# A change to a kernel

A Trainium2 kernel in raw Bass. Each change is traced through the code before it is run; then its result is given, and at the end why.

## The inputs

From the reference program:

~~~python
kernel_name = 'mk_gnn_preln_d2_gnn_r8_27dfb2'
~~~

The reference program's inputs, by name, type and shape:

~~~text
x: float32 [6250, 512]
src: int32 [100000]
dst: int32 [100000]
L0_gnn_W_src: float32 [512, 512]
L0_gnn_b_src: float32 [512]
L0_gnn_W_dst: float32 [512, 512]
L0_gnn_b_dst: float32 [512]
L0_gnn_W_val: float32 [512, 512]
L0_gnn_b_val: float32 [512]
L0_gnn_attn_l: float32 [8, 64]
L0_gnn_attn_r: float32 [8, 64]
L1_gnn_W1: float32 [512, 512]
L1_gnn_b1: float32 [512]
L1_gnn_W2: float32 [512, 512]
L1_gnn_b2: float32 [512]
~~~

## The kernel

This version passes the check below. Parts that the changes do not touch are left out, as marked.

~~~python
import numpy as np
import concourse.bass as bass
from concourse import mybir
from contextlib import ExitStack
F32 = mybir.dt.float32
BF16 = mybir.dt.bfloat16
F16 = mybir.dt.float16
I32 = mybir.dt.int32
ALU = mybir.AluOpType
ACT = mybir.ActivationFunctionType
AX = mybir.AxisListType
ds = bass.ds
P = 128
N, E, D, H = 6250, 100000, 512, 8
F = D // H
KC = D // P
TILES = -(-N // P)
NP = TILES * P
LAST = N - (TILES - 1) * P
J = -(-E // P)
EP = J * P
SLOTS = 8
BANKS = 4
AW = D + H
class Cut:
    def __init__(self, chunks):
        self.chunks = chunks
        self.edges = chunks * P
        self.groups = EP // self.edges
        self.slots = SLOTS // chunks
        unroll = 2 * self.slots
        self.steps = -(-(self.groups + TILES - 1) // unroll) * unroll
        self.blocks = -(-self.steps // P)
CUT = Cut(2)
CHUNK_BLOCKS = -(-J // P)
UNITS = J // 2
RING = (6, 8)
SIXTH = -(-2 ** 16 // 6)
GE = CUT.edges
GROUPS = CUT.groups
SP = CUT.steps
XL = 8
OS = 8
EARLY_X1 = 20
LATE_X1 = 16
IDX = 24
PER_IDX = IDX // 2
GPAD = -(-J // IDX) * IDX
LAG = 2
OFFS = 8
MSGS = 3
PAIRS = 3
WB = 12
ROW = 391
ROWS = EP // ROW
SEEK = 7
HALF = 24
XACT = 3
AHEAD = 8
GCOLS = 250
PCOLS = J - GCOLS
PB = -(-PCOLS // P)
Q = 4
ZW = 184
KT = 4
NA = -(-TILES // KT)
EARLY = 16
V1 = 9
V_AT = (V1 + 18, V1 + 25)
EXP_AT = (V1 + 31, V1 + 32)
W_AT = (V1 + 36, V1 + 37, V1 + 37, V1 + 38, V1 + 39, V1 + 39, TILES, TILES)
HT = 4
ER_LOAD = 104
RDEN = 8
XR = 4
SHORT = 3
BIG = 1e38
EPS = 1e-5
SLOPE = 0.2
class Step:
    def __init__(self, k, j, count, inner, turn=None):
        self.k, self.j, self.count, self.inner, self.turn = k, j, count, inner, turn
    def live(self, lag=0):
        return self.inner or 0 <= self.k - lag < self.count
    def past(self, n, lag=0):
        return self.inner or self.k - lag >= n
def pipelined(eng, count, unroll, lag, body, tail=0):
    lo = -(-(lag + unroll) // unroll) * unroll
    hi = lo + (count - tail - lo) // unroll * unroll
    for k in range(lo):
        body(Step(k, k % unroll, count, False, k // unroll))
    if hi > lo:
        with eng.Fori(0, (hi - lo) // unroll) as i:
            for j in range(unroll):
                body(Step(i * unroll + (lo + j), j, count, True, i + lo // unroll))
    for k in range(max(lo, hi), count + lag):
        body(Step(k, k % unroll, count, False, k // unroll))
def build(nc, x, src, dst, W_src, b_src, W_dst, b_dst, W_val, b_val, attn_l, attn_r, W1, b1, W2, b2, out):
    ctx = ExitStack()
    with ctx:
        def sb(name, shape, dt=F32):
            return ctx.enter_context(nc.sbuf_tensor(name, shape, dt))
        def ps(name, shape):
            return ctx.enter_context(nc.psum_tensor(name, shape, F32))
        def sem(name):
            return ctx.enter_context(nc.semaphore(name))
        def dram(name, shape, dt=F32):
            return nc.dram_tensor(name, shape, dt, kind="Internal").ap()
# ... lines 109 to 154 left out
        need_i = sb("need_i", [P, CUT.blocks], I32)
        slotcol_i = [sb(f"slotcol_i_{name}", [P, CUT.blocks], I32) for name in ("gat", "gcn")]
        ends_row = sb("ends_row", [1, UNITS + 1], I32)
# ... lines 158 to 202 left out
        def late_slot(k):
            return 2 * ((UNITS - RING[1] + k % LATE_X1 // 2) % RING[1]) + k % 2
        def x1_early(t):
            return early_x1[:, t, :] if t < 8 else rows[:, t - 8, :] if t < 16 else wmat[:, t - 16, 0:D]
        class Region:
            def __init__(self, ap):
                self.ap, self.at = ap, 0
            def __call__(self, n):
                self.at += n
                assert self.at <= self.ap.shape[1]
                return self.ap[:, self.at - n:self.at]
# ... lines 214 to 253 left out
        def low_blocks():
            whole, rest = divmod(PCOLS, P)
            blocks = [((misc, hist_ps)[lo // BANKS], lo, min(BANKS, whole - lo), P) for lo in range(0, whole, BANKS)]
            return blocks + [(sum_ps[0], whole, 1, rest)] * (rest > 0)
        def ht_out(slot):
            return rows[:, (4, 5, 0, 1)[slot], :]
        def acc(t):
            return big[:, ds(t * AW, D)]
        def first(t):
            return big[:, ds(t * D, D)]
# ... lines 264 to 270 left out
        ends_kept, tabs_kept, tabs_in, chunks_in = map(sem, ("ends_kept", "tabs_kept", "tabs_in", "chunks_in"))
# ... lines 272 to 329 left out
        def slot_total(t, par, per=16):
            return (t - par) * (per // 2) + per
        def all_landed(eng, pair, count):
            for b in range(2):
                n = sum(1 for k in range(count) if k // AHEAD % 2 == b)
                if n:
                    eng.wait_ge(pair[b], 16 * n)
        def all_kept(eng, pair, per=16):
            eng.wait_ge(pair[0], per * ((TILES + 1) // 2))
            eng.wait_ge(pair[1], per * (TILES // 2))
        def all_placed(eng):
            eng.wait_ge(w_placed, 2 * CUT.blocks)
            eng.wait_ge(w_placed_odd, 2 * CUT.blocks)
        waits_passed = {eng: sem(f"waits_passed_{eng}") for eng in ("pool", "dve")}
        def wait_alone(name, eng, which, value):
            eng.wait_ge(which, value)
            eng.sem_inc(waits_passed[name], 1)
        def on_all(vec):
            return vec.rearrange("(a n) -> a n", a=1).broadcast_to([P, D])
# ... lines 349 to 352 left out
        def _(dve):
            def did(ins):
                prep[0] += 1
                ins.then_inc(dve_prep, 1)
                dve.wait_ge(dve_prep, prep[0])
            def issue(ins):
                prep[0] += 1
                ins.then_inc(dve_prep, 1)
            def settle():
                dve.wait_ge(dve_prep, prep[0])
            def turned():
                pe_steps[0] += 1
                dve.wait_ge(pe_prep, pe_steps[0])
# ... lines 366 to 374 left out
            def statistics(chunks):
                for c in chunks:
                    dve.wait_ge(x_in[c], 16)
                    with dve.Fori(0, 2) as i:
                        for n in range(XL // 2):
                            t = i * (XL // 2) + (c * XL + n)
                            dve.bn_stats(stat[:, t, :], first(t)).then_inc(stat_set, 1)
# ... lines 382 to 414 left out
            def find_rows(g):
                at = slice(g * SEEK, (g + 1) * SEEK)
                if rows_counted[0]:
                    dve.wait_ge(counted, rows_counted[0])
                for t in range(at.start, at.stop):
                    issue(dve.tensor_scalar(below[:, t % SEEK, 0:ROWS - 1], hist_ps[:, 0:ROWS - 1], node[:, t:t + 1], None,
                                            ALU.is_lt, ALU.add, accum_out=row_of[:, t:t + 1]))
                settle()
                did(dve.tensor_copy(er_idx[:, at], row_of[:, at]))
                marks[f"rows{g}"] = prep[0]
            def count_in_rows(g):
                dve.wait_ge(seek_in[g % 2], 16 * SEEK * (g // 2 + 1))
                if rows_counted[0]:
                    dve.wait_ge(counted, rows_counted[0])
                rows_counted[0] += SEEK
                for t in range(g * SEEK, (g + 1) * SEEK):
                    dve.tensor_scalar(below[:, t % SEEK, 0:ROW], seek_ring[:, t % (2 * SEEK), :], node[:, t:t + 1], None,
                                      ALU.is_lt, ALU.add, accum_out=in_row[:, t:t + 1]).then_inc(counted, 1)
            def group_rows():
                dve.wait_ge(firsts_in, 32)
                (first_i, last_i), row = g_i, g_row
                counted, summed = first_i.bitcast(F32), last_i.bitcast(F32)
                did(dve.memset(row[:, 0, :], 1e6))
                did(dve.memset(row[:, 1, :], 0.0))
                did(dve.tensor_scalar(first_i, first_i, 7, None, ALU.arith_shift_right))
                did(dve.tensor_scalar(last_i, last_i, 7, None, ALU.arith_shift_right))
                did(dve.tensor_copy(row[:, 1, 0:GROUPS], first_i))
                did(dve.tensor_copy(row[:, 0, 0:GROUPS], last_i))
                did(dve.scalar_tensor_tensor(counted, row[:, 0, 0:GROUPS], 1.0, row[:, 1, 0:GROUPS], ALU.add, ALU.subtract))
                did(dve.tensor_tensor_scan(summed, ones[0:1, 0:1].to_broadcast([1, GROUPS]), counted, 0.0, ALU.mult, ALU.add))
                did(dve.tensor_tensor(row[:, 0, 0:GROUPS], summed, counted, ALU.subtract))
                did(dve.tensor_copy(first_i, summed))
                marks["ends_of_units"] = prep[0]
                did(dve.tensor_tensor(summed, row[:, 1, 0:GROUPS], row[:, 0, 0:GROUPS], ALU.subtract))
                did(dve.tensor_copy(row[:, 1, 0:1], summed[:, 0:1]))
                did(dve.tensor_tensor(row[:, 1, 1:GROUPS], summed[:, 1:GROUPS], summed[:, 0:GROUPS - 1], ALU.subtract))
            turned()
            for g in range(4):
                find_rows(g)
            statistics(range(HALF // XL, TILES // XL))
            dve.wait_ge(x_in[TILES // XL], 16)
            dve.bn_stats(stat[:, TILES - 1, :], first(TILES - 1)).then_inc(stat_set, 1)
            dve.wait_ge(stat_set, TILES)
            moments(1, slice(HALF, TILES))
            for g in range(2):
                count_in_rows(g)
            for g in range(4, TILES // SEEK):
# ... lines 462 to 467 left out
            for bank, lo in zip(mm, range(0, TILES, D // (2 * H))):
                n = min(D // (2 * H), TILES - lo)
                dve.tensor_tensor(eler[:, lo:lo + n, :], bank[:, 0:n * 2 * H].rearrange("p (t q) -> p t q", q=2 * H),
                                  blr[:, :].unsqueeze(1).to_broadcast([P, n, 2 * H]), ALU.add).then_inc(eler_set, 1)
# ... lines 472 to 475 left out
            def split(at, to):
                as_is = lambda ap: ap[:, 0:whole * KT, :].rearrange("p (a k) h -> p a k h", k=KT)
                parts = el_parts[:, at, :, :, :]
                return ((parts[:, :, :, 0:whole].rearrange("p k h a -> p a k h"), as_is(to)),
                        (parts[:, 0, :, whole], to[:, whole * KT, :]))
# ... lines 481 to 491 left out
            dve.wait_ge(counted, TILES)
            did(dve.scalar_tensor_tensor(small[:, 1, :], row_of, float(ROW), in_row, ALU.mult, ALU.add))
            marks["pos"] = prep[0]
            dve.wait_ge(edges_in, 16)
# ... lines 496 to 501 left out
            did(dve.tensor_tensor(hist[:, :], small[:, 2, :], small[:, 1, :], ALU.subtract))
            did(dve.tensor_scalar(hist[:, :], hist[:, :], 0.0, None, ALU.max))
            marks["hist"] = prep[0]
            did(dve.tensor_copy(small[:, 0, :], node_i[:, :]))
# ... lines 506 to 514 left out
            turned()
            for bank, lo, n, rows_in in low_blocks():
                issue(dve.tensor_copy(low_T[0:rows_in, lo:lo + n, :], bank[0:rows_in, 0:n * P].rearrange("p (b n) -> p b n", n=P)))
            settle()
            marks["low_T"] = prep[0]
            dve.wait_ge(step_of_set, 1)
            blocks = CUT.blocks
            turned()
            did(dve.memset(g_val, 1.0))
            did(dve.tensor_copy(g_first, tr[0][:, 0:blocks]))
            did(dve.tensor_copy(g_val[:, :, 1], tr[0][:, blocks:2 * blocks]))
            for g in range(blocks):
                issue(dve.tensor_scalar(g_from[:, g, :], step_of, g_first[:, g:g + 1], None, ALU.is_ge))
            settle()
            marks["from"] = prep[0]
            turned()
            cols = stepcols[:, :, :]
            did(dve.tensor_copy(cols[:, 0:2, :], tr[1][:, 0:2 * blocks].rearrange("p (b v) -> p v b", v=2)))
            did(dve.tensor_scalar(gidx[:, :], cols[:, 0, :], -1.0, None, ALU.add))
            marks["gidx"] = prep[0]
            did(dve.tensor_copy(need_i[:, :], cols[:, 0, :]))
            did(dve.tensor_scalar(slotcol_i[0][:, :], gidx[:, :], float(SIXTH), None, ALU.mult))
            did(dve.tensor_scalar(slotcol_i[0][:, :], slotcol_i[0][:, :], 16, None, ALU.arith_shift_right))
            did(dve.tensor_copy(cols[:, 4, :], slotcol_i[0][:, :]))
            did(dve.scalar_tensor_tensor(cols[:, 5, :], cols[:, 4, :], -float(RING[0]), cols[:, 0, :], ALU.mult, ALU.add))
            did(dve.tensor_scalar(slotcol_i[0][:, :], cols[:, 5, :], -1.0, float(2 * AW), ALU.add, ALU.mult))
            did(dve.tensor_scalar(slotcol_i[1][:, :], gidx[:, :], RING[1] - 1, None, ALU.bitwise_and))
            did(dve.tensor_scalar(slotcol_i[1][:, :], slotcol_i[1][:, :], float(2 * D), None, ALU.mult))
            did(dve.tensor_tensor(cols[:, 4, :], cols[:, 1, :], stepf[:, 0:blocks], ALU.add))
            did(dve.tensor_scalar(tile0[:, :], cols[:, 4, :], float(P), None, ALU.mult))
            did(dve.tensor_scalar(cols[:, 5, :], cols[:, 4, :], float(TILES - 1), float(AW), ALU.min, ALU.mult))
            marks["slots"] = prep[0]
            turned()
            did(dve.memset(slot_i[0:1, 0:LAG], 0))
            did(dve.tensor_copy(slot_i[0:1, LAG:LAG + blocks * P], mm[0][0:1, 0:blocks * P]))
            marks["slots_out"] = prep[0]
# ... lines 551 to 620 left out
            def scores(at):
                did(dve.tensor_tensor(el[:, at, :], el[:, at, :], top[:, at, :], ALU.add))
                did(dve.scalar_tensor_tensor(el[:, at, :], el[:, at, :], SLOPE, el[:, at, :], ALU.mult, ALU.max))
# ... lines 624 to 646 left out
            for i, (side, b) in enumerate(turns):
# ... lines 648 to 650 left out
                if side == "dst":
                    got = tr[i % 2][:, :].rearrange("p (b c w) -> p b w c", b=2, c=2)
                    for k in range(2):
                        n_w = min(P, SP - (b + k) * P)
                        at = slice((b + k) * P * 2, ((b + k) * P + n_w) * 2)
                        issue(dve.tensor_copy(ndrel[:, at].rearrange("p (w c) -> p w c", c=2), got[:, k, 0:n_w, :]))
                else:
                    n = min(D, J - b * P)
                    issue(dve.tensor_copy(src_group[:, b * P:b * P + n], tr[i % 2][:, 0:n]))
            settle()
# ... lines 661 to 663 left out
            def top_local(h):
                issue(dve.tensor_tensor_scan(top[:, late, h], pen[:, late], el[:, late, h], top[:, PCOLS - 1, h:h + 1],
                                             ALU.add, ALU.max))
            carries(top_local, False)
            marks["top"] = prep[0]
            def back_local(h):
                issue(dve.tensor_tensor_scan(top[:, ::-1, h], pen[:, 1:J + 1][:, ::-1], top[:, ::-1, h], -BIG,
                                             ALU.add, ALU.max))
            carries(back_local, True)
            for half, at in enumerate(halves):
# ... lines 674 to 679 left out
            for b in range(CUT.blocks):
                n_w = min(P, SP - b * P)
                for q in range(4):
                    i = 4 * b + q
# ... lines 684 to 686 left out
                                        tr[0][:, :].rearrange("p (q w) -> p w q", q=4)[:, 0:n_w, :]).then_inc(w_placed, 1)
            all_placed(dve)
            dve.wait_ge(v_sum, TILES)
            did(dve.memset(big[:, scanned:ringed], 0.0))
            def load_offs(k):
                return nc.values_load_multi_w_load_instructions(
                    slot_i[0:1, ds(k, OFFS)], engines=(mybir.EngineType.DVE,), min_val=0,
                    max_val=(TILES - 1) * AW, skip_runtime_bounds_check_because="clamped when the table is made")[1]
            def aggregate_weighted(a):
                offs, need, slot = [None], [None], [None]
                def step(s):
                    if s.j % OFFS == 0:
                        if s.live():
                            _, need[0] = nc.values_load_multi_w_load_instructions(
                                need_row[:, ds(s.turn * WB + s.j // 2, OFFS // 2)],
                                engines=(mybir.EngineType.DVE,), min_val=1, max_val=UNITS)
                            _, slot[0] = nc.values_load_multi_w_load_instructions(
                                slot_row[0][:, ds(s.k, OFFS)], engines=(mybir.EngineType.DVE,), min_val=0,
                                max_val=(RING[0] - 1) * 2 * AW, skip_runtime_bounds_check_because="masked when the table is made")
                        offs[0] = load_offs(s.k)
                    if s.live():
                        weights = w_ps[s.j // WB][:, s.j % WB, :].rearrange("p (c h) -> p c h", c=2)
                        if s.j % WB == 0:
                            dve.wait_ge(w_ps_set, s.turn * 2 + (s.j // WB + 1))
                        if s.j % 2 == 0:
                            dve.wait_ge(a["rows_ready"], need[0][s.j % OFFS // 2])
                        got = rows_wmat[:, ds(slot[0][s.j % OFFS], 2 * AW)].rearrange("p (c n) -> p c n", c=2)
                        dve.tensor_tensor(msgs[:, s.j % MSGS, :, 0:D].rearrange("p c (h f) -> p c h f", f=F),
                                          got[:, :, 0:D].rearrange("p c (h f) -> p c h f", f=F),
                                          weights.unsqueeze(3).to_broadcast([P, 2, H, F]), ALU.mult).then_inc(msg_set, 1)
                    if s.live(LAG):
                        w, bank = s.k - LAG, (s.j - LAG) % PAIRS
                        dve.wait_ge(a["step_sum"], w + 1)
                        if s.past(1, LAG):
                            dve.wait_ge(a["acc_added"], 2 * w)
                        o = offs[0][s.j % OFFS]
                        for half, bank_ps in enumerate((sum_ps[bank], half_ps[bank])):
                            part = big[:, ds(o + half * (AW // 2), AW // 2)]
                            dve.tensor_tensor(part, part, bank_ps[:, 0:AW // 2], ALU.add).then_inc(a["acc_added"], 1)
                pipelined(dve, SP, 2 * WB, LAG, step)
            def aggregate(a):
                offs = [None]
                def step(s):
                    if s.j % OFFS == 0:
                        offs[0] = load_offs(s.k)
                    if s.live(LAG):
                        w, bank = s.k - LAG, (s.j - LAG) % BANKS
                        dve.wait_ge(a["step_sum"], w + 1)
                        if s.past(1, LAG):
                            dve.wait_ge(a["acc_added"], w)
                        o = offs[0][s.j % OFFS]
                        dve.tensor_tensor(big[:, ds(o, D)], big[:, ds(o, D)], sum_ps[bank][:, :], ALU.add).then_inc(a["acc_added"], 1)
                pipelined(dve, SP, OFFS, LAG, step)
            dve.wait_ge(tabs_in, 64)
            dve.wait_ge(big_zeroed, 1)
            aggregate_weighted(agg[0])
            def bank_out(m, s, lag):
                if s.live(lag):
                    t, par = s.k - lag, (s.j - lag) % 2
                    dve.wait_ge(m["turned"], t + 1)
                    if s.past(2, lag):
                        dve.wait_ge(m["summed"], t - 1)
                    dve.tensor_copy(rows[:, 4 + par, :], tr[par][:, :]).then_inc(m["hT_set"], 1)
            dve.wait_ge(bval_in, 16)
            dve.wait_ge(agg[0]["acc_added"], 2 * SP)
            den = big[:, :].rearrange("p (t n) -> p t n", n=AW)[:, :, D:AW]
            def invert(lo, hi, before):
                dve.tensor_scalar(rden[:, lo:hi, :], den[:, lo:hi, :], 1e-16, None, ALU.max).then_inc(rden_set, 1)
                dve.wait_ge(rden_set, before + 1)
                dve.reciprocal(rden[:, lo:hi, :], rden[:, lo:hi, :]).then_inc(rden_set, 1)
                dve.wait_ge(rden_set, before + 2)
            invert(0, RDEN, 0)
            def begin_tile(s):
                t = s.k
                a_t = acc(t).rearrange("p (h f) -> p h f", f=F)
                dve.tensor_tensor(a_t, a_t, rden[:, t, :].unsqueeze(2).to_broadcast([P, H, F]),
                                  ALU.mult).then_inc(xr_scaled, 1)
                dve.wait_ge(xr_in[s.j], (t - s.j) * (16 // XR) + (16 + xr_before[s.j]))
                dve.scalar_tensor_tensor(xr_ring[:, s.j, :], bias[:, :], ind[:, ds(t, 1)], xr_ring[:, s.j, :],
                                         ALU.mult, ALU.add).then_inc(xb_set, 1)
            def tile_moments(t, par):
                wait_alone("dve", dve, x1_set, t + 1)
                dve.bn_stats(x1_stats[:, par, :], acc(t)).then_inc(x1_stat, 1)
                wait_alone("dve", dve, x1_stat, t + 1)
                dve.bn_aggr(mv[:, par, :], x1_stats[:, par, :]).then_inc(x1_var, 1)
            def tile_scale(t, par, reused):
                dve.wait_ge(x1_std, t + 1)
                if reused:
                    dve.wait_ge(mids[0]["h_set"], t - 1)
                dve.reciprocal(rstd[:, par:par + 1], std[:, par:par + 1]).then_inc(x1_rstd, 1)
                dve.wait_ge(x1_rstd, t + 1)
                dve.tensor_scalar(nmr[:, par:par + 1], mv[:, par, 0:1], rstd[:, par:par + 1], -1.0,
                                  ALU.mult, ALU.mult).then_inc(x1_nmr, 1)
# ... lines 780 to 800 left out
            def between(s):
                if s.live():
                    t = s.k
                    dve.scalar_tensor_tensor(acc(t), acc(t), dinv[:, ds(t, 1)], bias[:, :],
                                             ALU.mult, ALU.add).then_inc(mids[1]["y_set"], 1)
                bank_out(mids[1], s, 2)
                if s.live(4):
                    t = s.k - 4
                    dve.wait_ge(mids[1]["seeded"], t + 1)
                    dve.scalar_tensor_tensor(acc(t), b2_row, small[:, 6, ds(t, 1)], acc(t),
                                             ALU.mult, ALU.add).then_inc(b_added, 1)
# ... lines 812 to 815 left out
            def finish(t, x1):
                dve.wait_ge(relu_set, t + 1)
                dve.tensor_tensor(acc(t), acc(t), x1, ALU.add).then_inc(out_set, 1)
# ... lines 819 to 822 left out
            for k in range(TILES - EARLY_X1):
                if k >= LATE_X1 and k % 2 == 0:
                    n = 1 + (k - LATE_X1) // 2
                    dve.wait_ge(x1_in[n], 16 * min(2, TILES - EARLY_X1 - k) + x1_before[n])
                finish(k + EARLY_X1, gcn_ring[:, late_slot(k), :])
        def load_x(eng, c):
            eng.dma_start(big[:, c * XL * D:(c + 1) * XL * D].rearrange("p (t d) -> p t d", d=D),
                          x[c * XL * P:(c + 1) * XL * P, :].rearrange("(t p) d -> p t d", p=P)).then_inc(x_in[c], 16)
        @block.sync
        def _(sp):
# ... lines 833 to 843 left out
            def load_firsts(s):
                with nc.allow_non_contiguous_dma(reason="first and last dst of every group"):
                    sp.dma_start(g_i[s], dst_rows[:, s * (GE - 1):s * (GE - 1) + 1].rearrange(
                        "g e -> e g")).then_inc(firsts_in, 16)
# ... lines 848 to 862 left out
            for t in range(TILES):
# ... lines 864 to 875 left out
                if t == 36:
                    with nc.allow_non_contiguous_dma(reason="single dst at the borders of partitions"):
                        sp.dma_start(edgecols_i[1:P, 0:1], dst_flat[0:P - 1, J - 1:J]).then_inc(borders_in, 16)
                        sp.dma_start(edgecols_i[0:P - 1, 1:2], dst_flat[1:P, 0:1]).then_inc(borders_in, 16)
# ... lines 880 to 895 left out
            by_block = low_tab.rearrange("(b r) n -> r b n", r=P)
            for bank, lo, n, rows_in in low_blocks():
                sp.dma_start(by_block[0:rows_in, lo:lo + n, :], low_T[0:rows_in, lo:lo + n, :]).then_inc(low_kept, 16)
            sp.wait_ge(low_kept, 16 * len(low_blocks()))
            def load_tabs():
                sp.wait_ge(ends_kept, 16)
                sp.wait_ge(tabs_kept, 48)
                sp.dma_start(ends_row[:, 0:UNITS], ends_tab).then_inc(tabs_in, 16)
                for n in range(2):
                    sp.dma_start(slot_row[n], slot_tab[n].rearrange("b p -> (b p)")[0:SP].rearrange(
                        "(a n) -> a n", a=1)).then_inc(tabs_in, 16)
                with nc.allow_non_contiguous_dma(reason="the count of every second step"):
                    sp.dma_start(need_row, need_tab.rearrange("b p -> (b p)")[0:SP].rearrange(
                        "(a n two) -> a n two", a=1, two=2)[:, :, 1]).then_inc(tabs_in, 16)
            def load_idx(at, b):
                sp.dma_start(row_idx[:, b, :], src_group[:, ds(at, IDX)]).then_inc(idx_in[b], 16)
            def load_x1(k):
                done = x1_in[0] if k < LATE_X1 else x1_in[1 + (k - LATE_X1) // 2]
                t = k + EARLY_X1
                sp.dma_start(gcn_ring[:, late_slot(k), :], x1_tab[t * P:(t + 1) * P, :]).then_inc(done, 16)
            def relay(a, done, refill=False):
                units, freed, free = a["units"], a["freed"], [None]
                def step(s):
                    g, u = s.k, s.j % units
                    sp.wait_ge(a["rows_in"][u], s.turn * (2 * PER_IDX // units * 32) + (s.j // units * 32 + 32 + a["rows_before"][u]))
                    sp.sem_inc(a["rows_ready"], 1)
                    if s.j % PER_IDX == 0 and (s.inner or g + PER_IDX < UNITS):
                        load_idx((s.turn * 2 + (s.j // PER_IDX + 1)) * IDX, (s.j // PER_IDX + 1) % 2)
                    if s.j % 4 == 0:
                        lo = freed if not s.inner and g == 0 else 0
                        n = 4 if s.inner else min(4, UNITS - g)
                        _, ends = nc.values_load_multi_w_load_instructions(
                            ends_row[:, ds(g + lo - freed, n - lo)], engines=(mybir.EngineType.SP,), min_val=1,
                            max_val=SP)
                        free[0] = (None,) * lo + tuple(ends)
                    if s.past(freed):
                        sp.wait_ge(done, free[0][s.j % 4])
                        sp.sem_inc(a["slot_free"], 1)
                        if refill and not s.inner and g - freed >= UNITS - units:
                            for c in range(2):
                                load_x1(2 * (g - freed - (UNITS - units)) + c)
                pipelined(sp, UNITS, 2 * PER_IDX, 0, step)
                if refill:
                    sp.wait_ge(done, SP)
                    for k in range(LATE_X1 - 2 * freed, LATE_X1):
                        load_x1(k)
            def load_low(s):
                if s.past(4):
                    sp.wait_ge(src_hot_set, (s.k - 3) * (KT - 1))
                    sp.wait_ge(far_dist, s.k - 3)
                if not s.inner and s.k == ER_LOAD:
                    all_landed(sp, er_scattered, TILES)
                    sp.dma_start(er.rearrange("p j h -> p (j h)"),
                                 er_tab[0:EP, :].rearrange("(p j) h -> p (j h)", j=J)).then_inc(er_in, 16)
                sp.dma_start(low_all[:, s.j, :], low_tab[ds(s.k * Q, Q), :].rearrange("q n -> (q n)").rearrange(
                    "(a n) -> a n", a=1).broadcast_to([P, Q * P])).then_inc(low_in[s.j], 16)
            pipelined(sp, PCOLS // Q, 4, 0, load_low, tail=PCOLS // Q - ER_LOAD)
            with nc.allow_non_contiguous_dma(reason="one step of the tables per partition"):
                sp.dma_start(need_tab.rearrange("b p -> p b"), need_i[:, :]).then_inc(tabs_kept, 16)
                for n in range(2):
                    sp.dma_start(slot_tab[n].rearrange("b p -> p b"), slotcol_i[n][:, :]).then_inc(tabs_kept, 16)
            sp.wait_ge(dve_prep, marks["tables"])
            load_idx(0, 0)
            all_landed(sp, el_in, GCOLS)
            load_tabs()
            by_part = w_tab.rearrange("g n -> (g n)").rearrange("(p n) -> p n", p=P)
            for half, at in enumerate(halves):
                at = slice(at.start * H, at.stop * H)
                sp.wait_ge(w_exp, half + 1)
                sp.dma_start(by_part[:, at], edge[:, at]).then_inc(w_kept, 16)
            relay(agg[0], msg_set)
            load_idx(0, 0)
            sp.wait_ge(msg_set, SP)
            sp.wait_ge(agg[0]["onehot_set"], SP)
            def load_xr(t, slot):
                sp.dma_start(xr_ring[:, slot, :], x[ds(t * P, P), :]).then_inc(xr_in[slot], 16)
            for t in range(2):
                load_xr(t, t)
            sp.dma_start(wmat[:, :, 0:D], W1.rearrange("(k p) n -> p k n", p=P)).then_inc(mids[0]["w_in"], 16)
            for t in range(2, XR):
                load_xr(t, t)
            def keep_table(m, tab, s, lag):
                if s.live(lag):
                    t, par = s.k - lag, (s.j - lag) % 2
                    sp.wait_ge(m["tab_set"], t + 1)
                    sp.dma_start(tab[ds(t * P, P), :], rows[:, 6 + par, :]).then_inc(m["kept"][par], 16)
            def residual(s):
                if s.live(2):
                    t = s.k - 2
                    sp.wait_ge(x1_set, t + 1)
                    sp.dma_start(x1_tab[ds(t * P, P), :], acc(t)).then_inc(x1_kept[s.j % 2], 16)
                    ahead = t + XR
                    if s.inner or ahead < TILES - 1:
                        load_xr(ahead, (s.j + 2) % XR)
                    elif ahead == TILES - 1:
                        sp.dma_start(xr_ring[0:LAST, ahead % XR, :], x[ahead * P:N, :]).then_inc(xr_in[ahead % XR], 16)
                keep_table(mids[0], h2_tab, s, 5)
# ... lines 993 to 996 left out
            sp.dma_start(b2_row, on_all(b2)).then_inc(b_in[1], 16)
            sp.wait_ge(mids[0]["summed"], TILES)
            sp.dma_start(wmat[:, :, 0:D], W2.rearrange("(k p) n -> p k n", p=P)).then_inc(mids[1]["w_in"], 16)
            all_kept(sp, x1_kept)
            relay(agg[1], agg[1]["step_sum"])
            load_idx(0, 0)
            for t in range(8):
                sp.dma_start(x1_early(t), x1_tab[t * P:(t + 1) * P, :]).then_inc(x1_early_in, 16)
            def between(s):
                keep_table(mids[1], h3_tab, s, 0)
# ... lines 1007 to 1012 left out
            for t in range(TILES):
                sp.wait_ge(out_set, t + 1)
                n = min(P, N - t * P)
                sp.dma_start(out[t * P:t * P + n, :], acc(t)[0:n, :]).then_inc(out_kept, 16)
                if EARLY_X1 <= t < TILES - LATE_X1:
# ... lines 1018 to 1020 left out
        def _(pool):
# ... lines 1022 to 1052 left out
            def collect_dst():
                pool.wait_ge(dve_prep, marks["gidx"])
                for b in range(CUT.blocks):
                    pool.indirect_dma_start(dst_i_of[:, b, :], None, dst_rows,
                                            bass.IndirectOffsetOnAxis(ap=gidx[:, b:b + 1], axis=0)).then_inc(stepdst_in, 16)
            pool.wait_ge(el_kept, 16)
            pool.wait_ge(edges_in, 16)
            def collect(lo, hi):
                for n in range(lo, hi):
                    if n % AHEAD == 0 and n >= 2 * AHEAD:
                        pool.wait_ge(el_in[n // AHEAD % 2], n // (2 * AHEAD) * (16 * AHEAD))
                    at = PCOLS + n
                    pool.indirect_dma_start(el[:, at, :], None, el_tab, bass.IndirectOffsetOnAxis(
                        ap=src_flat[:, at:at + 1], axis=0)).then_inc(el_in[n // AHEAD % 2], 16)
# ... lines 1067 to 1088 left out
            def gather(tab, a, ring):
                def step(s):
                    g, u, b = s.k, s.j % a["units"], s.j // PER_IDX
                    if s.past(a["units"]):
                        wait_alone("pool", pool, a["slot_free"], g - a["units"] + 1)
                    if s.j % PER_IDX == 0:
                        wait_alone("pool", pool, idx_in[b], s.turn * 16 + (16 + a["idx_before"][b]))
                    for i in range(2):
                        n = s.j % PER_IDX * 2 + i
                        pool.indirect_dma_start(
                            ring[:, 2 * u + i, :], None, tab,
                            bass.IndirectOffsetOnAxis(ap=row_idx[:, b, n:n + 1], axis=0)).then_inc(a["rows_in"][u], 16)
                pipelined(pool, UNITS, 2 * PER_IDX, 0, step)
            pool.wait_ge(dve_prep, marks["tables"])
            all_kept(pool, v_kept)
            gather(v_tab, agg[0], gat_ring)
            def residual(s):
                if s.live():
                    t = s.k
                    wait_alone("pool", pool, xr_scaled, t + 1)
                    wait_alone("pool", pool, xb_set, t + 1)
                    pool.tensor_tensor(acc(t), acc(t), xr_ring[:, s.j, :], ALU.add).then_inc(x1_set, 1)
# ... lines 1111 to 1117 left out
        def _(act):
# ... lines 1119 to 1122 left out
            def load_ht(t, slot):
                act.dma_start(ht_ring[:, slot, :], ht_tab[ds(t, 1), :, :].rearrange("a p n -> p (a n)")).then_inc(ht_in[slot], 16)
            def deviations(n, at):
                act.wait_ge(ln_set, 9 * n + 7)
                act.activation(ln[:, 3, at], ln[:, 1, at], ACT.Sqrt, bias=epsc[:, 0:1]).then_inc(std_set, 1)
                act.wait_ge(ln_set, 9 * n + 9)
# ... lines 1129 to 1157 left out
            def value(s):
                t, par = s.k, s.j % 2
                act.wait_ge(v_sum, t + 1)
                if s.past(2):
                    act.wait_ge(v_kept[par], slot_total(t - 2, par))
                act.activation(rows[:, par, :], sm[par][:, :], ACT.Copy).then_inc(v_set, 1)
                if s.inner or t + HT < TILES:
                    load_ht(t + HT, s.j)
                act.wait_ge(v_set, t + 1)
                act.dma_start(v_tab[ds(t * P, P), :], rows[:, par, :]).then_inc(v_kept[par], 16)
# ... lines 1168 to 1170 left out
            def far(s):
                g, par = s.k, s.j % 2
                act.wait_ge(low_in[s.j], (g - s.j) * 4 + (16 + low_before[s.j]))
                act.activation(src_far[:, par, :], low_all[:, s.j, :], ACT.Abs, bias=far_id[:, 0:1]).then_inc(far_dist, 1)
                act.wait_ge(far_dist, g + 1)
                if s.past(2):
                    act.wait_ge(el_summed, g - 1)
                act.activation(src_hot[:, par, KT - 1, :], src_far[:, par, :], ACT.Relu,
                               bias=ones[:, 0:1], scale=-1.0).then_inc(far_set, 1)
            pipelined(act, PCOLS // Q, 4, 0, far)
            def exponentials(half):
                at = halves[half]
                act.wait_ge(dve_prep, marks[f"arg{half}"])
                act.activation(el[:, at, :], el[:, at, :], ACT.Exp).then_inc(w_exp, 1)
            def place_odd(n):
                b, lo = divmod(n, 2)
                n_w, q = min(P, SP - b * P), 2 * lo + 1
                if n == 0:
                    act.wait_ge(dve_prep, marks["tables"])
                    act.wait_ge(w_kept, 32)
                act.wait_ge(w_turned, 4 * b + q + 1)
                act.activation(w_step[:, b * P:b * P + n_w, 4 * q:4 * q + 4],
                               tr[1][:, :].rearrange("p (q w) -> p w q", q=4)[:, 0:n_w, :], ACT.Copy).then_inc(w_placed_odd, 1)
# ... lines 1194 to 1202 left out
            def weights_out(n, b):
                at = ds(n * WB, WB) if isinstance(n, int) and n * WB + WB <= SP or not isinstance(n, int) else slice(n * WB, SP)
                n_w = WB if not isinstance(n, int) else min(WB, SP - n * WB)
                act.activation(w_ps[b][:, 0:n_w, :], w_step[:, at, :], ACT.Copy).then_inc(w_ps_set, 1)
            def make_onehots(a):
                def step(s):
                    n = s.k
                    if s.past(1):
                        act.wait_ge(a["onehot_set"], n)
                    for c in range(2):
                        act.activation(dist[:, c, :], iota[:, :], ACT.Abs,
                                       bias=ndrel[:, ds(n * 2 + c, 1)]).then_inc(a["dist_set"], 1)
                    act.wait_ge(a["dist_set"], 2 * n + 2)
                    if s.past(2):
                        act.wait_ge(a["step_sum"], n - 1)
                    if a["weighted"]:
                        act.activation(msgs[:, s.j % MSGS, :, D:AW], w_step[:, ds(n, 1), :].rearrange("p w (c h) -> p (w c) h", c=2),
                                       ACT.Copy)
                    act.activation(onehot[:, s.j % 2, :, :], dist[:, :, :], ACT.Relu,
                                   bias=ones[:, 0:1], scale=-1.0).then_inc(a["onehot_set"], 1)
                    if a["weighted"] and s.j % WB == 2:
                        half = s.j // WB
                        batch = s.turn * 2 + (half + 1)
                        if s.inner or batch * WB < SP:
                            weights_out(batch, (half + 1) % 2)
# ... lines 1228 to 1234 left out
            def table_out(m, s, lag):
                if s.live(lag):
                    t, par = s.k - lag, (s.j - lag) % 2
                    act.wait_ge(m["summed"], t + 1)
                    if s.past(2, lag):
                        act.wait_ge(m["kept"][par], slot_total(t - 2, par))
                    act.activation(rows[:, 6 + par, :], mm[par][:, :], ACT.Copy).then_inc(m["tab_set"], 1)
                    if m is mids[0]:
                        act.wait_ge(x1_kept[par], slot_total(t, par))
                    act.activation(acc(t), mm[par][:, :], ACT.Copy, scale=2.0).then_inc(m["seeded"], 1)
            def normalized(t, par, reused):
                act.wait_ge(x1_nmr, t + 1)
                if reused:
                    act.wait_ge(mids[0]["turned"], t - 1)
                act.activation(rows[:, 2 + par, :], acc(t), ACT.Relu,
                               bias=nmr[:, par:par + 1], scale=rstd[:, par:par + 1]).then_inc(mids[0]["h_set"], 1)
            def residual(s):
                first_tiles = not s.inner and s.k < SHORT + 2
                if s.live(1):
                    t, par = s.k - 1, (s.j - 1) % 2
                    act.wait_ge(x1_var, t + 1)
                    act.activation(std[:, par:par + 1], mv[:, par, 1:2], ACT.Sqrt,
                                   bias=eps_deg[:, ds(t, 1)], scale=deg[:, ds(t, 1)]).then_inc(x1_std, 1)
                if first_tiles and 1 <= s.k <= SHORT:
                    normalized(s.k - 1, (s.k - 1) % 2, s.k >= 3)
                if s.live(2) and not (first_tiles and s.k - 2 < SHORT):
                    normalized(s.k - 2, s.j % 2, s.past(2, 2))
                table_out(mids[0], s, 4)
            pipelined(act, TILES, 2, 4, residual)
            make_onehots(agg[1])
            def between(s):
                if s.live(1):
                    t, par = s.k - 1, (s.j - 1) % 2
                    act.wait_ge(mids[1]["y_set"], t + 1)
                    if s.past(2, 1):
                        act.wait_ge(mids[1]["turned"], t - 1)
                    act.activation(rows[:, 2 + par, :], acc(t), ACT.Relu,
                                   scale=dinv[:, ds(t, 1)]).then_inc(mids[1]["h_set"], 1)
                table_out(mids[1], s, 3)
# ... lines 1274 to 1276 left out
            def finish(s):
                act.activation(acc(s.k), acc(s.k), ACT.Relu, scale=dinv[:, ds(s.k, 1)]).then_inc(relu_set, 1)
            pipelined(act, TILES, 7, 0, finish)
        @block.tensor
        def _(pe):
            pe.wait_ge(ident_set, 2)
            pe.wait_ge(dve_prep, marks["lasts"])
            pe.matmul(hist_ps[:, 0:ROWS - 1], ones[0:1, :], lasts, start=True, stop=True).then_inc(pe_prep, 1)
            def turn(bank, slot, done):
                for k in range(KC):
                    last = nc.tensor.transpose(bank[:, k * P:(k + 1) * P], rows[:, slot, k * P:(k + 1) * P], ident[:, :])
                last.then_inc(done, 1)
            def product(bank, slot, rhs, done):
                for k in range(KC):
                    last = nc.tensor.matmul(bank, rows[:, slot, k * P:(k + 1) * P], rhs(k), start=(k == 0), stop=(k == KC - 1))
                last.then_inc(done, 1)
            for k in range(TILES + 8):
                if k < TILES:
# ... lines 1295 to 1319 left out
            def value(s):
                t, par = s.k, s.j % 2
                pe.wait_ge(ht_in[s.j], (t - s.j) * 4 + 32)
                if s.past(2):
                    pe.wait_ge(v_set, t - 1)
                for k in range(KC):
                    last = pe.matmul(sm[par][:, :], ht_ring[:, s.j, k * P:(k + 1) * P], wmat[:, k, 0:D],
                                     start=(k == 0), stop=(k == KC - 1))
                last.then_inc(v_sum, 1)
            values_done = [0]
            def values(n):
                for t in range(values_done[0], values_done[0] + n):
                    value(Step(t, t % HT, TILES, False))
                values_done[0] += n
# ... lines 1334 to 1381 left out
            def turn_blocks():
                turns = [4] * (CUT.blocks // 2) + [min(4, CHUNK_BLOCKS - b) for b in range(0, CHUNK_BLOCKS, 4)]
                for i, n in enumerate(turns):
                    pe.wait_ge(dve_prep, marks[f"block{i}"])
                    for k in range(n):
                        last = pe.transpose(tr[i % 2][:, k * P:(k + 1) * P], b_f[:, i % 2, k * P:(k + 1) * P], ident[:, :])
                    last.then_inc(pe_prep, 1)
                    if i in (0, 2):
                        values(1)
# ... lines 1391 to 1418 left out
                def step(s):
                    w, bank = s.k, s.j % PAIRS
                    pe.wait_ge(a["onehot_set"], w + 1)
                    pe.wait_ge(msg_set, w + 1)
                    if s.past(PAIRS):
                        pe.wait_ge(a["acc_added"], 2 * (w - PAIRS + 1))
                    for n in range(2):
                        for bank_ps, lo, hi in ((sum_ps[bank], 0, AW // 2), (half_ps[bank], AW // 2, AW)):
                            last = pe.matmul(bank_ps[:, 0:hi - lo], onehot[:, s.j % 2, n, :], msgs[:, s.j % MSGS, n, lo:hi],
                                             start=(n == 0), stop=(n == 1))
                    last.then_inc(a["step_sum"], 1)
                pipelined(pe, SP, 4 * PAIRS, 0, step)
            def aggregate(a):
                need, slot = [None], [None]
                def step(s):
                    w, bank = s.k, s.j % BANKS
                    if s.j == 0:
                        _, need[0] = nc.values_load_multi_w_load_instructions(
                            need_row[:, ds(s.turn * (OFFS // 2), OFFS // 2)], engines=(mybir.EngineType.PE,),
                            min_val=1, max_val=UNITS)
                        _, slot[0] = nc.values_load_multi_w_load_instructions(
                            slot_row[1][:, ds(w, OFFS)], engines=(mybir.EngineType.PE,), min_val=0,
                            max_val=(RING[1] - 1) * 2 * D, skip_runtime_bounds_check_because="masked when the table is made")
                    if s.j % 2 == 0:
                        pe.wait_ge(a["rows_ready"], need[0][s.j // 2])
                    pe.wait_ge(a["onehot_set"], w + 1)
                    if s.past(BANKS):
                        pe.wait_ge(a["acc_added"], w - BANKS + 1)
                    for n in range(2):
                        last = pe.matmul(sum_ps[bank][:, :], onehot[:, s.j % 2, n, :], edge[:, ds(slot[0][s.j] + n * D, D)],
                                         start=(n == 0), stop=(n == 1))
                    last.then_inc(a["step_sum"], 1)
                pipelined(pe, SP, OFFS, 0, step)
            all_placed(pe)
            pe.wait_ge(v_set, TILES)
            aggregate_weighted(agg[0])
            def dense_layer(m, lag):
                pe.wait_ge(m["w_in"], 16)
                def step(s):
                    if s.live(lag):
                        t, par = s.k - lag, (s.j - lag) % 2
                        pe.wait_ge(m["h_set"], t + 1)
                        if s.past(2, lag):
                            pe.wait_ge(m["hT_set"], t - 1)
                        turn(tr[par], 2 + par, m["turned"])
                    if s.live(lag + 1):
                        t, par = s.k - lag - 1, (s.j - lag - 1) % 2
                        pe.wait_ge(m["hT_set"], t + 1)
                        if s.past(2, lag + 1):
                            pe.wait_ge(m["seeded"], t - 1)
                        product(mm[par][:, :], 4 + par, lambda k: wmat[:, k, 0:D], m["summed"])
                pipelined(pe, TILES, 2, lag + 1, step)
            dense_layer(mids[0], 0)
            pe.wait_ge(tabs_in, 64)
            aggregate(agg[1])
            dense_layer(mids[1], 0)
            aggregate(agg[2])
_INS = ["x", "src", "dst", "L0_gnn_W_src", "L0_gnn_b_src", "L0_gnn_W_dst", "L0_gnn_b_dst", "L0_gnn_W_val", "L0_gnn_b_val",
        "L0_gnn_attn_l", "L0_gnn_attn_r", "L1_gnn_W1", "L1_gnn_b1", "L1_gnn_W2", "L1_gnn_b2"]
def kernel(**inputs):
    import concourse.bacc as bacc
    from concourse.bass_utils import run_bass_kernel_spmd as run
    nc = bacc.Bacc("TRN2", target_bir_lowering=False, num_devices=1)
    arrays, args = {}, []
    for name in _INS:
        a = np.ascontiguousarray(inputs[name])
        arrays[name] = a
        args.append(nc.dram_tensor(name, a.shape, mybir.dt.from_np(a.dtype), kind="ExternalInput").ap())
    out = nc.dram_tensor("out", [N, D], F32, kind="ExternalOutput").ap()
    build(nc, *args, out)
    return run(nc, [arrays], core_ids=[0]).results[0]["out"]
~~~

## The check

Each version is built for the chip and then run in the instruction-level simulator with its race detector on. The run must end, and the outputs must be finite and agree with the reference within bounds. A version can fail by a data race, a semaphore race, a deadlock, NaN or inf, wrong values, a read of memory that it has not written, or a refusal by the build. The simulator fills memory that was never written with NaN and refuses most reads of bytes that still belong to an earlier tile.

## Change 1, to the kernel above

~~~diff
--- before.py
+++ after.py
@@ -48,6 +48,7 @@
 GPAD = -(-J // IDX) * IDX
 LAG = 2
 OFFS = 8
+WORD = 1023
 MSGS = 3
 PAIRS = 3
 WB = 12
@@ -443,7 +444,7 @@
                 did(dve.scalar_tensor_tensor(counted, row[:, 0, 0:GROUPS], 1.0, row[:, 1, 0:GROUPS], ALU.add, ALU.subtract))
                 did(dve.tensor_tensor_scan(summed, ones[0:1, 0:1].to_broadcast([1, GROUPS]), counted, 0.0, ALU.mult, ALU.add))
                 did(dve.tensor_tensor(row[:, 0, 0:GROUPS], summed, counted, ALU.subtract))
-                did(dve.tensor_copy(first_i, summed))
+                did(dve.tensor_scalar(first_i, summed, 1.0, float(SP), ALU.max, ALU.min))
                 marks["ends_of_units"] = prep[0]
                 did(dve.tensor_tensor(summed, row[:, 1, 0:GROUPS], row[:, 0, 0:GROUPS], ALU.subtract))
                 did(dve.tensor_copy(row[:, 1, 0:1], summed[:, 0:1]))
@@ -532,7 +533,7 @@
             did(dve.tensor_copy(cols[:, 0:2, :], tr[1][:, 0:2 * blocks].rearrange("p (b v) -> p v b", v=2)))
             did(dve.tensor_scalar(gidx[:, :], cols[:, 0, :], -1.0, None, ALU.add))
             marks["gidx"] = prep[0]
-            did(dve.tensor_copy(need_i[:, :], cols[:, 0, :]))
+            did(dve.tensor_scalar(need_i[:, :], cols[:, 0, :], 1.0, float(UNITS), ALU.max, ALU.min))
             did(dve.tensor_scalar(slotcol_i[0][:, :], gidx[:, :], float(SIXTH), None, ALU.mult))
             did(dve.tensor_scalar(slotcol_i[0][:, :], slotcol_i[0][:, :], 16, None, ALU.arith_shift_right))
             did(dve.tensor_copy(cols[:, 4, :], slotcol_i[0][:, :]))
@@ -699,7 +700,8 @@
                         if s.live():
                             _, need[0] = nc.values_load_multi_w_load_instructions(
                                 need_row[:, ds(s.turn * WB + s.j // 2, OFFS // 2)],
-                                engines=(mybir.EngineType.DVE,), min_val=1, max_val=UNITS)
+                                engines=(mybir.EngineType.DVE,), min_val=1, max_val=UNITS,
+                                skip_runtime_bounds_check_because="clamped when the table is made")
                             _, slot[0] = nc.values_load_multi_w_load_instructions(
                                 slot_row[0][:, ds(s.k, OFFS)], engines=(mybir.EngineType.DVE,), min_val=0,
                                 max_val=(RING[0] - 1) * 2 * AW, skip_runtime_bounds_check_because="masked when the table is made")
@@ -709,7 +711,7 @@
                         if s.j % WB == 0:
                             dve.wait_ge(w_ps_set, s.turn * 2 + (s.j // WB + 1))
                         if s.j % 2 == 0:
-                            dve.wait_ge(a["rows_ready"], need[0][s.j % OFFS // 2])
+                            dve.wait_ge(a["rows_ready"], need[0][s.j % OFFS // 2] & WORD)
                         got = rows_wmat[:, ds(slot[0][s.j % OFFS], 2 * AW)].rearrange("p (c n) -> p c n", c=2)
                         dve.tensor_tensor(msgs[:, s.j % MSGS, :, 0:D].rearrange("p c (h f) -> p c h f", f=F),
                                           got[:, :, 0:D].rearrange("p c (h f) -> p c h f", f=F),
@@ -917,19 +919,19 @@
                 units, freed, free = a["units"], a["freed"], [None]
                 def step(s):
                     g, u = s.k, s.j % units
-                    sp.wait_ge(a["rows_in"][u], s.turn * (2 * PER_IDX // units * 32) + (s.j // units * 32 + 32 + a["rows_before"][u]))
-                    sp.sem_inc(a["rows_ready"], 1)
-                    if s.j % PER_IDX == 0 and (s.inner or g + PER_IDX < UNITS):
-                        load_idx((s.turn * 2 + (s.j // PER_IDX + 1)) * IDX, (s.j // PER_IDX + 1) % 2)
                     if s.j % 4 == 0:
                         lo = freed if not s.inner and g == 0 else 0
                         n = 4 if s.inner else min(4, UNITS - g)
                         _, ends = nc.values_load_multi_w_load_instructions(
                             ends_row[:, ds(g + lo - freed, n - lo)], engines=(mybir.EngineType.SP,), min_val=1,
-                            max_val=SP)
+                            max_val=SP, skip_runtime_bounds_check_because="clamped when the table is made")
                         free[0] = (None,) * lo + tuple(ends)
+                    sp.wait_ge(a["rows_in"][u], s.turn * (2 * PER_IDX // units * 32) + (s.j // units * 32 + 32 + a["rows_before"][u]))
+                    sp.sem_inc(a["rows_ready"], 1)
+                    if s.j % PER_IDX == 0 and (s.inner or g + PER_IDX < UNITS):
+                        load_idx((s.turn * 2 + (s.j // PER_IDX + 1)) * IDX, (s.j // PER_IDX + 1) % 2)
                     if s.past(freed):
-                        sp.wait_ge(done, free[0][s.j % 4])
+                        sp.wait_ge(done, free[0][s.j % 4] & WORD)
                         sp.sem_inc(a["slot_free"], 1)
                         if refill and not s.inner and g - freed >= UNITS - units:
                             for c in range(2):
@@ -1435,12 +1437,12 @@
                     if s.j == 0:
                         _, need[0] = nc.values_load_multi_w_load_instructions(
                             need_row[:, ds(s.turn * (OFFS // 2), OFFS // 2)], engines=(mybir.EngineType.PE,),
-                            min_val=1, max_val=UNITS)
+                            min_val=1, max_val=UNITS, skip_runtime_bounds_check_because="clamped when the table is made")
                         _, slot[0] = nc.values_load_multi_w_load_instructions(
                             slot_row[1][:, ds(w, OFFS)], engines=(mybir.EngineType.PE,), min_val=0,
                             max_val=(RING[1] - 1) * 2 * D, skip_runtime_bounds_check_because="masked when the table is made")
                     if s.j % 2 == 0:
-                        pe.wait_ge(a["rows_ready"], need[0][s.j // 2])
+                        pe.wait_ge(a["rows_ready"], need[0][s.j // 2] & WORD)
                     pe.wait_ge(a["onehot_set"], w + 1)
                     if s.past(BANKS):
                         pe.wait_ge(a["acc_added"], w - BANKS + 1)
~~~

### Trace

1. The hunks in order.
 - New constant `WORD = 1023`.
 - `group_rows`: `tensor_copy(first_i, summed)` becomes a max 1.0 / min SP write into the same `first_i`.
 - Step tables: `need_i` gets max 1.0 / min UNITS instead of a copy of `cols[:, 0, :]`.
 - DVE `aggregate_weighted`: the `need_row` load skips its runtime check, and the `rows_ready` wait takes `need & WORD`.
 - SP `relay`: the `ends_row` load moves ahead of the `rows_in` wait, `sem_inc(rows_ready)` and `load_idx`. It skips its check, and the `done` wait takes `& WORD`.
 - PE `aggregate`: the same skip and mask for `need_row`.

2. Constants. N=6250 gives TILES=49. E=100000 gives J=782 and EP=100096. GE=256, so GROUPS=391 and UNITS=391. `slots` is 4 and `unroll` 8. Steps are ceil((391+48)/8)*8 = 440, so SP=440 and `blocks`=4. Both 440 and 391 lie below 1024. `& 1023` therefore returns every legal value unchanged: 1, 391 and 440 stay as they are.

3. Does the first clamp change a table value? `counted` is last+1-first per group, at least 1 for sorted dst. `summed` is its running sum. The first entry is at least 1. The last is at most 391+48=439, since each tile border adds at most one. The bounds 1 and 440 cut nothing, and the replaced load carried `min_val=1, max_val=SP` with a check, which the passing version met.

4. Is the clamp's destination still needed under another name? `counted` is `first_i.bitcast(F32)`, so the write destroys `counted`. Its last reader is `tensor_tensor(row[:, 0, 0:GROUPS], summed, counted, ALU.subtract)`, one `did` earlier, and `did` waits on `dve_prep`. The next op reads `row` and writes `summed`, and `summed` lives in `last_i`, which is untouched. Both forms write int32 from whole-number fp32 values below 2^24, which is exact. The input and output are single-partition SBUF tiles, and two immediates are a form already used in this kernel (`-1.0, float(2 * AW)` into int32). One `did` replaces one `did`, so every `marks` value, `ends_of_units` included, stays the same.

5. The second clamp. `need_i` is [P, 4] int32, and `cols[:, 0, :]` is [P, 4] fp32. Entries for real steps 0..439 lie in 1..391 and pass unchanged. Entries 440..511 may be clamped, but `need_tab...[0:SP]` leaves them out of `need_row`. `gidx` and `cols[:, 5, :]` still read the unclamped `cols[:, 0, :]`, so row gathers and slots are unaffected. The count of `did` calls is again equal.

6. Masked waits on DVE and PE. For `aggregate_weighted`, `s.j` runs 0..23, loads occur at j=0, 8, 16, and each brings four `need` words for steps j+1, j+3, j+5, j+7. At j=2 the index is `2 % 8 // 2` = 1, as before. A middle trip, turn 5, j=16, reads `need_row` at 5*12+8=68, which is step 136's pair. The last step, k=439, waits for at most 391, and SP raises `rows_ready` 391 times. PE at w=432 reads words 216..219, inside the 220 columns. Both engines wait on `tabs_in` 64 before these loads. The masked operand is an expression over a loaded value, which is a form the register layer lowers. Would dropping the runtime check remove a needed order? It only removes a comparison; every word is inside its range by steps 3 and 5.

7. The moved load in `relay`. SP issues `sp.dma_start(ends_row[:, 0:UNITS], ends_tab).then_inc(tabs_in, 16)`. The Trainium skill's DMA page says issue on the same queue is no substitute for the completion wait and only the full completion increment shows that data has landed. No SP wait on `tabs_in` is printed. Did the old `rows_in` wait supply it? It counts Pool gathers, whose printed waits are `marks["tables"]`, `v_kept`, `idx_in` and `slot_free`. None of those met before the first gather follows a wait on `tabs_in`. `idx_in[0]` comes from a load issued before `load_tabs`. On the printed lines the old wait thus gave `ends_row` no order, and removing it from the front takes none away. Some Pool lines before `gather` are left out and cannot be judged.

8. Does the load now come too early in time? Between `load_tabs()` and `relay` SP still executes `sp.wait_ge(w_exp, half + 1)` for both halves. `load_tabs` itself follows `all_landed(sp, el_in, GCOLS)`. The printed score, scan and `Exp` work follows in DVE and ACT order and ends in `w_exp`. The Trainium skill puts a DMA's fixed cost near 2 µs; that chain of scans over hundreds of columns and several heads is plausibly far longer, though partly unseen. The gathers run on their own queue, so `rows_in[0]` may already have been met when SP arrived, in which case the old position was no later in practice.

9. The first, middle and last trips of `relay`. At g=0, `lo = freed` and `ends_row[0:4-freed]` is read; the `None` entries are skipped because `s.past(freed)` is false for them. In the loop, g=24 reads four words at 24-freed. `lo`=24, `hi`=24+15*24=384, the tail is 384..390, and g=388 loads 3 words, at indices 0..2 of `s.j % 4`. `free[0]` is replaced at j%4==0 before that step's `done` wait, as before. The moved statements use nothing that the load writes.

10. Does the reorder risk a deadlock or an overwritten index? `rows_ready` still rises before the `done` wait in every step, so the consumers that raise `msg_set` or `step_sum` are not held. The load blocks on no semaphore. `load_idx` still follows the `rows_in` wait, so `row_idx` is refilled at the same point, and `idx_in` counts are unchanged. The second and third relays read an `ends_row` that landed long before.

11. Weighing. The riskiest access is the earlier `ends_row` register load; the two `sp.wait_ge(w_exp, half + 1)` lines still stand in front of it, and no printed `tabs_in` order was lost. Remaining doubt lies in the left-out Pool lines and the masking expression. Values, counts and order otherwise agree with the earlier version, so the forecast is a pass.

Verdict before the run: it passes the check (chance of passing: 86 in 100).

### Result

The version failed with a data race.

~~~text
RaceCondition: Single-core race (core 0)
READ(ends_row) without proper synchronization with prior op WRITE(ends_row) that updates tabs_in to 16, but this READ only waited on tabs_in >= 0. The prior op is SDMA packets on HWDGE queue of SP (qSPDynamicHW) engines 0 (#218 on engine 0).
Prior Instruction I-4901 :  SP DMACopy wait:S[tabs_kept]>=48 out=[dt.int32@ends_row_set:[[392, 1], [1, 391]]] in=[dt.int32@ends_tab_set:[[1, 1], [1, 391]]] queue=qSPDynamicHW mode=Copy oob_is_err=True cce_op=AluOpType.bypass single_packet=False ant_dge_precooked=True  update:S[tabs_in]+=16
Current Instruction I-4912 :  SP TensorLoad out=[R[SP_tmp_load_ends_row_4909], R[SP_tmp_load_ends_row_4910], R[SP_tmp_load_ends_row_4911]] in=[dt.int32@ends_row_set:[[392, 1], [1, 3]]] 
~~~

## Trying a fix

The message pairs the SP DMA that writes 391 words of `ends_row` with an SP register load of three words, which has waited for `tabs_in` only to 0. `load_tabs` issues that DMA after `tabs_kept` reaches 48, but the two `w_exp` waits before `relay` order only the exponentials. Change 1 moved the `ends_row` load ahead of the `rows_in` wait. As the old position passed, that wait likely carried the order through left-out Pool lines; step 7 dismissed it. Issue on one queue does not land data. The repair needs a real completion wait: `load_tabs` sends four DMAs of 16 to `tabs_in`, so only 64 shows that all landed. One wait before the first `relay` keeps the moved load and covers later relays by program order. The printed DVE and PE aggregations already wait for 64.

~~~diff
--- before.py
+++ after.py
@@ -966,4 +966,5 @@
                 sp.wait_ge(w_exp, half + 1)
                 sp.dma_start(by_part[:, at], edge[:, at]).then_inc(w_kept, 16)
+            sp.wait_ge(tabs_in, 64)
             relay(agg[0], msg_set)
             load_idx(0, 0)
~~~

All four increments of `tabs_in` are issued by SP before the new wait and depend on nothing after it, so it cannot deadlock, and every `ends_row` load now follows the landed table. No count or memory size changes. The clamps, masks and early load remain. The remaining risk is a fault hidden behind this early one, such as another order that the moved load lost or a masked wait that behaves differently; the printed code shows neither. Chance of passing: 92 in 100.

The patched version passed the check.

The run confirms the wait as the cure, though not on a chip. It gives up only the chance to start the first `relay` before all four table loads land. Because they share `tabs_in`, 64 is the count that proves `ends_row` complete. The clamps, masks and early load stay. The passing run tested them together and proves no hunk alone. The first try's words on "left-out Pool lines" were a guess; no other printed place needs mending.

## Why change 1 failed

The Trainium skill's DMA page decides: the full completion increment shows that data has landed. Before the change the load stood behind `rows_in`. The page's strongly ordered increment, which lands after earlier writes of its engine across queues, may have been the cover, but no printed line starts the gather after the table's DMA, so what ordered the old load stays open. On a chip the `w_exp` delay makes stale words improbable, not impossible; one could free a slot early or stall SP.

The trace in hindsight. Step 7 went wrong. It found that "No SP wait on `tabs_in` is printed" and concluded that "removing it from the front takes none away". It searched only for semaphore waits in Pool's program and did not consider the strongly ordered increment. Whatever the old protection was, the new first read of `ends_row` had no wait on its own DMA's semaphore, while DVE and PE each execute `wait_ge(tabs_in, 64)` before their table loads.

Step 8 then put elapsed time in the place of order: "the old position was no later in practice". Step 10 noted that "The load blocks on no semaphore" as a point about deadlock and missed that this was the race. Step 11 rested its forecast on steps 7 and 8.

The arithmetic of steps 2, 3, 6 and 9 holds on recount, with one slip in step 6: k=439 has j=7 and makes no `rows_ready` wait, so the last such wait is at k=438. It is harmless. The patched version passed with the moved load, the clamps and the masks in place.

To carry over. When a register load of a DMA-filled table moves ahead of a wait, find the order that runs to the read from that DMA's full completion count, or from that of a later DMA on the same queue whose strongly ordered increments come from every engine the first one used: a wait on the reading engine, or a wait on another engine that a later semaphore hands on to it. If none stands before the new place, neither elapsed time nor an apparently unrelated old wait closes the question.
